# A change to a kernel

A Trainium2 kernel in raw Bass. Each change is traced through the code before it is run; then its result is given, and at the end why.

## The inputs

The reference program's inputs, by name, type and shape:

~~~text
L0_attn_x: float32 [2, 2048, 256]
L0_attn_qkv_w: float32 [256, 768]
L0_attn_qkv_b: float32 [768]
L0_attn_out_w: float32 [256, 256]
L0_attn_out_b: float32 [256]
L0_ffn_g1: float32 [256]
L0_ffn_be1: float32 [256]
L0_ffn_mix_w: float32 [256, 256]
L0_ffn_mix_b: float32 [256]
L0_ffn_g2: float32 [256]
L0_ffn_be2: float32 [256]
L0_ffn_router_w: float32 [256, 8]
L0_ffn_w1: float32 [8, 256, 1024]
L0_ffn_b1: float32 [8, 1024]
L0_ffn_w2: float32 [8, 1024, 256]
L0_ffn_b2: float32 [8, 256]
~~~

## The kernel

This version passes the check below. Parts that the changes do not touch are left out, as marked.

~~~python
import concourse.bass as bass
from concourse import mybir
from contextlib import ExitStack
F32 = mybir.dt.float32
BF16 = mybir.dt.bfloat16
I32 = mybir.dt.int32
U32 = mybir.dt.uint32
ALU = mybir.AluOpType
ACT = mybir.ActivationFunctionType
AX = mybir.AxisListType
B, S, D = 2, 2048, 256
H, HD = 16, 16
E, F = 8, 1024
P = 128
BH = B * H
T = B * S
NT = T // P
KT = S // P
QC = S // 512
KC = D // P
GT = 4
GROUPS = NT // GT
PARTS = 3
# ... lines 24 to 29 left out
QUAD = 4
UNITS = H // QUAD
REGION = T + P
ROW = D + 2
# ... lines 34 to 36 left out
SLOT_TILES = 6
# ... lines 38 to 40 left out
    def sb(self, name, shape, dtype):
        return self.stack.enter_context(self.nc.sbuf_tensor(name, shape, dtype))
    def ps(self, name, shape, dtype=F32):
        return self.stack.enter_context(self.nc.psum_tensor(name, shape, dtype))
    def sem(self, name):
        return self.stack.enter_context(self.nc.semaphore(name))
class Chain:
    def __init__(self, engine, sem, base=0):
        self.engine, self.sem, self.base, self.n = engine, sem, base, 0
# ... lines 50 to 53 left out
def constants(nc, dram, keep):
    with ExitStack() as stack:
# ... lines 56 to 62 left out
        turned = m.sem("co_turned")
        with nc.Block() as block:
# ... lines 65 to 70 left out
            def _(pe):
                pe.wait_ge(filled, 4)
                pe.wait_ge(loaded, 16)
                nc.tensor.transpose(p_b[:, :], b_in[:, :], keep["identity"][:, :]).then_inc(turned, 1)
            @block.vector
            def _(dve):
                nc.vector.memset(b_in[:, :], 0.0).then_inc(zeroed, 1)
                dve.wait_ge(turned, 1)
# ... lines 79 to 81 left out
                for tile in (keep["identity"], keep["identity16"]):
                    nc.gpsimd.memset(tile[:, :], 0.0).then_inc(filled, 1)
                pool.wait_ge(filled, 2)
                for tile in (keep["identity"], keep["identity16"]):
                    nc.gpsimd.affine_select(out=tile[:, :], in_=tile[:, :], compare_op=ALU.not_equal, fill=1.0,
                                            base=0, pattern=[[-1, P]], channel_multiplier=1).then_inc(filled, 1)
def project(nc, dram, keep, hi_all, squares, key_sum, select):
    with ExitStack() as stack:
# ... lines 90 to 122 left out
        identity, v_all = keep["identity"], keep["v_all"]
        with nc.Block() as block:
            def store_parts(sp, b, c):
                for ft in range(4):
                    sp.wait_ge(lo_ready, b * (4 * QC) + 4 * c + ft + 1 + 4)
# ... lines 128 to 134 left out
            def _(sp):
# ... lines 136 to 139 left out
                sp.sem_inc(x_turned, 4)
                for i in range(4):
                    sp.sem_inc(stored[i], 32)
# ... lines 143 to 146 left out
                with sp.Fori(0, B) as b:
                    for c in range(QC):
                        sp.wait_ge(x_turned, b * (2 * QC) + 2 * c + 4)
# ... lines 150 to 154 left out
                for i in range(4):
                    sp.wait_ge(stored[i], 32 * (GROUPS + 1))
            @block.vector
            def _(dve):
# ... lines 159 to 181 left out
                dve.sem_inc(rest_ready, 4)
                dve.sem_inc(xT_ready[1], 1)
                dve.sem_inc(v_ready, 2)
# ... lines 185 to 188 left out
                with dve.Fori(0, B) as b:
                    for c in range(QC):
                        for ft in range(4):
                            at = b * (4 * QC) + 4 * c + ft
                            dve.wait_ge(hi_ready, at + 1)
                            dve.wait_ge(lo_ready, at + 1)
# ... lines 195 to 198 left out
                        for i in range(2):
                            dve.wait_ge(v_done, b * (2 * QC) + 2 * c + i + 1)
                            dst = v_all[:, bass.ds(b * H, H), 4 * c + 2 * i:4 * c + 2 * i + 2, :]
                            nc.vector.tensor_tensor(
# ... lines 203 to 205 left out
                                .broadcast_to([P, 2, H, HD]), ALU.add).then_inc(v_ready, 1)
            @block.scalar
            def _(act):
                act.sem_inc(xT_ready[0], 1)
# ... lines 210 to 214 left out
                with act.Fori(0, B) as b:
                    for c in range(QC):
                        for ft in range(5):
                            if ft < 4:
                                at = b * (4 * QC) + 4 * c + ft
                                act.wait_ge(qk_done, at + 1)
# ... lines 221 to 224 left out
                            if ft > 0:
                                at = b * (4 * QC) + 4 * c + ft - 1
                                act.wait_ge(rest_ready, at + 1 + 4)
                                act.wait_ge(stored[ft - 1], b * (32 * QC) + 32 * c + 32)
# ... lines 229 to 232 left out
            def _(pool):
                nc.gpsimd.memset(select[:, :, :], 1.0).then_inc(filled, 1)
                for kc in range(KC):
                    pool.wait_ge(filled, 2 * kc + 1)
# ... lines 237 to 239 left out
                    pool.wait_ge(filled, 2 * kc + 2)
# ... lines 241 to 246 left out
                pool.sem_inc(lo_ready, 4)
                with pool.Fori(0, B) as b:
                    for c in range(QC):
                        for ft in range(4):
                            pool.wait_ge(mid_ready, b * (4 * QC) + 4 * c + ft + 1)
# ... lines 252 to 256 left out
            def _(pe):
# ... lines 258 to 261 left out
                def turn_x(u, pairs, g):
                    pe.wait_ge(loaded_x[u], pairs * 16 + 16)
                    for kc in range(KC):
                        pe.wait_ge(xT_ready[kc], g + 1)
# ... lines 266 to 271 left out
                with pe.Fori(0, B) as b:
                    for c in range(QC):
                        for kc in range(KC):
                            pe.wait_ge(xT_ready[kc], b * QC + c + 2)
                        for ft in range(4):
                            pe.wait_ge(rest_ready, b * (4 * QC) + 4 * c + ft + 1)
# ... lines 278 to 282 left out
                        for i in range(2):
                            pe.wait_ge(v_ready, b * (2 * QC) + 2 * c + i + 1)
# ... lines 285 to 298 left out
def maxima(nc, dram, keep):
    with ExitStack() as stack:
# ... lines 301 to 308 left out
        turned = m.sb("mx_turned", [PARTS * KT, P], BF16)
# ... lines 310 to 319 left out
        with nc.Block() as block:
            @block.sync
            def _(sp):
                wide = sp.value_load(keep["wide"][0:1, 0:1], min_val=0, max_val=P)
                with sp.If(wide > 0):
                    sp.sem_inc(stored, 16)
                    sp.sem_inc(parts_turned, 1)
                    with sp.Fori(0, BH) as bh:
# ... lines 328 to 330 left out
                        sp.dma_start(dram["negmax"][bass.ds(bh, 1), :, :].rearrange("o t (a n) -> (o t a) n", n=P),
                                     turned[:, :]).then_inc(stored, 16)
                    sp.wait_ge(stored, 16 * (BH + 1))
            @block.tensor
            def _(pe):
                wide = pe.value_load(keep["wide"][0:1, 0:1], min_val=0, max_val=P)
                with pe.If(wide > 0):
                    with pe.Fori(0, BH) as bh:
                        pe.wait_ge(loaded, (bh + 1) * (16 * 12))
                        for qt in range(KT):
                            if qt >= 2:
                                pe.wait_ge(reduced, bh * KT + qt - 1)
# ... lines 343 to 352 left out
            def _(dve):
                wide = dve.value_load(keep["wide"][0:1, 0:1], min_val=0, max_val=P)
                with dve.If(wide > 0):
                    nc.vector.memset(columns[:, :], 0.0)
                    with dve.Fori(0, BH) as bh:
                        steps = Chain(dve, split, bh * 4)
                        for qt in range(KT):
                            dve.wait_ge(scored, bh * KT + qt + 1)
                            nc.vector.tensor_reduce(negmax[:, qt:qt + 1], p_s[qt % 2][:, :], AX.X, ALU.max, negate=True
                                                    ).then_inc(reduced, 1)
                        dve.wait_ge(reduced, bh * KT + KT)
# ... lines 364 to 371 left out
                        nc.vector.tensor_copy(turned[:, :], p_turn[0:PARTS * KT, :]).then_inc(row_ready, 1)
def bounds(nc, dram, keep, hi_all, squares, key_sum, select):
    with ExitStack() as stack:
# ... lines 375 to 399 left out
        with nc.Block() as block:
# ... lines 401 to 414 left out
            def _(pe):
                def per_head(dst, b, weights, moving, sem):
# ... lines 417 to 465 left out
def inverse_root(dve, steps, out, var, w):
    v, half, y = dve, w["half"], out
# ... lines 468 to 483 left out
        last = dve.bn_stats(w["stats"][:, a, :], inp[:, a, :])
# ... lines 485 to 500 left out
        last = dve.tensor_scalar(out[:, a, :], inp[:, a, :], w["rstd"][:, a:a + 1], w["shift"][:, a:a + 1],
                                 ALU.mult, ALU.add)
    steps.then(last)
def norm_scratch(m, name, tiles=GT):
    w = {"stats": m.sb(name + "_stats", [P, tiles, 6], F32),
         "bits": m.sb(name + "_bits", [P, tiles], I32)}
    for n in ("var", "apart", "mean2", "rstd", "shift", "half", "t"):
        w[n] = m.sb(f"{name}_{n}", [P, tiles], F32)
    return {n: t[tuple(slice(None) for _ in t.shape)] for n, t in w.items()}
def load_k(sp, dram, keep, b, q):
    for n, part in enumerate(K_ORDER):
        src = dram["qk"][1][part, (b * H + q * QUAD) * HD:(b * H + (q + 1) * QUAD) * HD, :]
        sp.dma_start(keep["k_rows"][n * HD:(n + 1) * HD, quad(q), :],
                     src.rearrange("(h w) n -> w h n", w=HD)).then_inc(keep["loaded_k"][q], 16)
def attend_route_experts(nc, dram, keep):
    PAIR = 2
    BUFFERS = 3
    NG = KT * QUAD // PAIR
    RING = 6
    NB = UNITS * NG
# ... lines 521 to 531 stand in the diff
        k_rows = keep["k_rows"]
        probs_at = BH * KT * HD
        q_at = probs_at + RING * PAIR * 512
        probs = keep["w2_place"][:, probs_at:q_at].rearrange("p (r n) -> p r n", r=RING)
        q_rows = [keep["w2_place"][:, q_at + u * 1024:q_at + (u + 1) * 1024].bitcast(BF16)
# ... lines 537 to 544 stand in the diff
        out_w = m.sb("rt_out_w", [P, KC, D], F32)
        mix_w = m.sb("rt_mix_w", [P, KC, D], F32)
        router_w = m.sb("rt_router_w", [P, KC, E], F32)
# ... lines 548 to 550 left out
        norm1 = m.sb("rt_norm1", [P, GT, D], F32)
        total = m.sb("rt_total", [P, GT, D], F32)
        x2 = m.sb("rt_x2", [P, GT, D], F32)
        sent_rows = m.sb("rt_sent_rows", [P, 2, GT, ROW], F32)
        turned = m.sb("rt_turned", [P, KC, 512], F32)
# ... lines 556 to 584 left out
        W1_RING = 3
        XR = SLOT_TILES
# ... lines 587 to 598 left out
        rows_now = v_one[0][:, :, :, :].rearrange("p h a w -> p (h a w)")[:, 0:XR * ROW].rearrange("p (r n) -> p r n", r=XR)
# ... lines 600 to 605 left out
        v_copied = m.sem("at_v_copied")
        scored = m.sem("at_scored")
# ... lines 608 to 614 stand in the diff
        loaded_x = m.sem("rt_loaded_x")
        constants_ready = m.sem("rt_constants_ready")
# ... lines 617 to 637 left out
        loaded_w1 = [m.sem(f"ex_loaded_w1_{u}") for u in range(W1_RING)]
        loaded_rows = [m.sem(f"ex_loaded_rows{r}") for r in range(XR)]
# ... lines 640 to 650 left out
        identity = keep["identity"]
        STEPS = 3 * LN_STEPS + 19
# ... lines 653 to 660 stand in the diff
        def held_before(n):
            earlier = [m for m in range(n) if slot(m) == slot(n)]
            return earlier[-1] if earlier else max(m for m in range(NB) if slot(m) == slot(n)) - NB
        def rounds_reading(n):
            before = 0 if n >= 0 else NR
            n = n % NB
            return (n // NG) * KT + n % NG // PAIR + 1 - before
# ... lines 668 to 671 left out
                return {2: (0,), 3: (1,)}.get(g, ())
            return (g // PAIR,) if g % PAIR else ()
# ... lines 674 to 680 stand in the diff
                def load_q(b, c, q, unit):
                    u = q % 2
                    sp.wait_ge(scored, unit * NG + NG)
                    cols = bass.ds(c * 512, 512)
                    for n, part in enumerate(Q_ORDER):
                        src = dram["qk"][0][part, (b * H + q * QUAD) * HD:(b * H + (q + 1) * QUAD) * HD, cols]
                        sp.dma_start(q_rows[u][n * HD:(n + 1) * HD, :, :],
                                     src.rearrange("(h w) n -> w h n", w=HD)).then_inc(loaded_q[u], 16)
# ... lines 689 to 694 stand in the diff
                                 ).then_inc(loaded_x, 16)
# ... lines 696 to 699 left out
                sp.sem_inc(scored, 2 * NG)
# ... lines 701 to 707 left out
                for dst, src in ((out_w, "out_w"), (mix_w, "mix_w"), (router_w, "router_w")):
                    sp.dma_start(dst[:, :, :], dram[src].rearrange("(s p) n -> p s n", p=P)).then_inc(loaded_w, 16)
                for name in rows:
# ... lines 711 to 726 stand in the diff
                    sp.dma_start(w2[:, e, :, :], dram["w2"][e].rearrange("(s p) n -> p s n", p=P)
                                 ).then_inc(loaded_w2, 16)
                def load_rows(i, r):
                    row = sp.value_load(keep["tile_row"][0:1, bass.ds(i, 1)], min_val=0, max_val=E * REGION - P)
                    if not (isinstance(i, int) and i < XR):
                        sp.wait_ge(added, i * 16 - XR * 16 + 16)
                    sp.dma_start(rows_now[:, r, :], dram["rows_in"][bass.ds(row, P), :]).then_inc(loaded_rows[r], 16)
                def load_w1(i, u):
                    e = sp.value_load(keep["tile_expert"][0:1, bass.ds(i, 1)], min_val=0, max_val=E - 1)
                    src = dram["w1"][bass.ds(e, 1), :, :].rearrange("o (s p) n -> p (o s) n", p=P)
                    if not (isinstance(i, int) and i < W1_RING):
                        sp.wait_ge(hidden, i * 2 - W1_RING * 2 + 2)
                    sp.dma_start(w1_now[u][:, :, :], src).then_inc(loaded_w1[u], 16)
# ... lines 740 to 752 stand in the diff
                sp.wait_ge(scored, 2 * NG + LAST * NB + 2 * NG)
                load_w2(2)
                load_w2(3)
                keep_sum(LAST - 1)
                sp.wait_ge(planned, 1)
                sp.wait_ge(v_copied, GROUPS * UNITS)
                load_w1(0, 0)
                load_w1(1, 1)
# ... lines 761 to 766 stand in the diff
                    load_rows(r, r)
                sp.wait_ge(scored, 2 * NG + LAST * NB + NB)
# ... lines 769 to 781 stand in the diff
                for e in range(E):
                    end = sp.value_load(keep["ends"][0:1, e:e + 1], min_val=0, max_val=E * REGION - P)
# ... lines 784 to 791 stand in the diff
                with sp.Fori(EARLY_TURNS, TURNS - 1) as turn:
                    load_turn(turn, XR)
                load_turn(TURNS - 1, TILES - (TURNS - 1) * XR)
            @block.gpsimd
            def _(pool):
                def copy_v(unit, heads):
                    pool.wait_ge(weighed, unit * KT + KT)
                    nc.gpsimd.tensor_copy(v_one[heads[1] % 2][:, :, :, 0:HD],
                                          v_all[:, bass.ds(heads[0] * H + heads[1] * QUAD, QUAD), :, :]
                                          ).then_inc(v_copied, 1)
                def route(i, q):
# ... lines 803 to 820 left out
                    if q == 3:
# ... lines 822 to 830 left out
                        pool.sem_inc(sent, 1)
# ... lines 832 to 848 left out
                pool.sem_inc(weighed, LEAD)
# ... lines 850 to 854 left out
                pool.sem_inc(kept, 1)
                pool.sem_inc(sent, 1)
                pool.sem_inc(x_biased, 1)
                pool.sem_inc(kept_stored, 16)
# ... lines 859 to 887 left out
                def send_last(k):
                    if k == 0:
                        pool.wait_ge(placed, LAST + 1)
# ... lines 891 to 898 left out
                for turn in range(TAIL_TURNS + 1):
                    for r in range(XR):
# ... lines 901 to 904 left out
                        if i == SEND_AFTER + GT:
                            pool.wait_ge(scattered, GROUPS * (16 * 2 * GT))
                            pool.sem_inc(sent, 1)
                with pool.Fori(TAIL_TURNS + 1, EARLY_TURNS) as turn:
                    for r in range(XR):
                        finish(turn * XR + r, r)
                pool.wait_ge(planned, 2)
                pool.wait_ge(kept_stored, 16 * (GROUPS + 1))
                with pool.Fori(EARLY_TURNS, TURNS - 1) as turn:
                    for r in range(XR):
                        finish(turn * XR + r, r)
                for i in range((TURNS - 1) * XR, TILES):
                    finish(i, i % XR)
                pool.wait_ge(added, TILES * 16)
            @block.scalar
            def _(act):
                def exponentials(i, routed):
                    for n in range(NB):
                        act.wait_ge(scored, i * NB + scored_before(n) + 2 * NG)
# ... lines 924 to 930 stand in the diff
                    nc.scalar.activation(prob[:, :, :], logit[:, :, :], ACT.Exp).then_inc(router_exp, 1)
# ... lines 932 to 962 left out
                act.sem_inc(h_ready, 4)
                act.sem_inc(y_scaled, 2)
# ... lines 965 to 984 left out
            def _(pe):
                def score(i, n):
                    q, g = n // NG, n % NG
                    if g == 0 or n == 2:
                        pe.wait_ge(loaded_k[q], (i // QC) * (16 * 6) + 16 * (6 if q == 0 else 7))
                        pe.wait_ge(loaded_q[q % 2], i * (2 * 16 * 7) + (q // 2 + 1) * (16 * 7))
                    for s in range(PAIR):
                        kt, h = (g * PAIR + s) // QUAD, (g * PAIR + s) % QUAD
# ... lines 993 to 997 left out
                def weigh(i, q, kt):
                    if kt == 0:
                        pe.wait_ge(v_copied, i * UNITS + q + 1)
                        pe.wait_ge(o_copied, i * UNITS + q + 1)
                    for h in range(QUAD):
                        g, s = (kt * QUAD + h) // PAIR, (kt * QUAD + h) % PAIR
                        last = nc.tensor.matmul(p_o[32 * h:32 * h + 32, :], v_one[q % 2][:, h, kt, :],
# ... lines 1005 to 1017 stand in the diff
                        last = nc.tensor.transpose(small[:, a * P:(a + 1) * P], src[:, a, kc * P:(kc + 1) * P],
                                                   keep["identity"][:, :])
                    last.then_inc(small_done, 1)
                def quarters(out, weights, moving, start, stop, lone=False):
                    for j in range(0, P, 32):
# ... lines 1023 to 1035 stand in the diff
                        last.then_inc(small_done, 1)
                    return int(done)
                def count(i, job):
                    pe.wait_ge(both_ready, i + 1)
                    pe.wait_ge(small_read, job + 1)
                    quarters(small[:, 0:GT * E], lower, both[:, :, :], True, True)
# ... lines 1042 to 1072 stand in the diff
                    return 1
                def attend(i, routed, is_last, job):
                    for n in range(NB):
# ... lines 1076 to 1078 left out
                        elif not is_last:
                            score(i + 1, FIRST[n + BUFFERS - NB])
# ... lines 1081 to 1092 stand in the diff
                pe.sem_inc(o_copied, 1)
                pe.sem_inc(small_read, 1)
                for n in FIRST:
                    score(0, n)
# ... lines 1097 to 1103 stand in the diff
                    if not (isinstance(i, int) and i == 0):
                        pe.wait_ge(xT_ready, i)
                    for kc in range(KC):
                        last = nc.tensor.transpose(p_x[:, kc, :], rows_now[:, r, kc * P:(kc + 1) * P], identity[:, :])
                    last.then_inc(x_turned, 1)
                def hide(turn, r, i):
                    u, slot = r % 2, r % W1_RING
                    pe.wait_ge(xT_ready, i + 1)
                    pe.wait_ge(loaded_w1[slot], turn * (16 * (XR // W1_RING)) + 16 * (r // W1_RING) + 16)
                    pe.wait_ge(h_ready, i * 2 + 2)
                    for fc in range(FC):
                        for kc in range(KC):
                            last = nc.tensor.matmul(p_h[u][:, fc, :], w1_now[slot][:, kc, fc * P:(fc + 1) * P],
                                                    xT[:, u, kc, :], start=(kc == 0), stop=(kc == KC - 1))
# ... lines 1118 to 1130 left out
                def tile(turn, r, left, between=None):
                    i = turn * XR + r
                    if left > 1:
                        hide(turn + (r + 1) // XR, (r + 1) % XR, i + 1)
                    if between:
                        between(2 * i + 1)
                    if left > 3:
                        turn_x(turn + (r + 3) // XR, (r + 3) % XR, i + 3)
                    reduce(r, i)
# ... lines 1140 to 1152 stand in the diff
                route_last(0)
                turn_x(0, 2, 2)
                pe.wait_ge(loaded_w2, 16 * E)
                for lap in range(TAIL_TURNS):
                    for r in range(XR):
                        tile(lap, r, TILES, route_last)
                with pe.Fori(TAIL_TURNS, EARLY_TURNS) as lap:
                    for r in range(XR):
                        tile(lap, r, TILES)
                pe.wait_ge(planned, 2)
                with pe.Fori(EARLY_TURNS, TURNS - 1) as lap:
                    for r in range(XR):
                        tile(lap, r, TILES)
                for i in range((TURNS - 1) * XR, TILES):
                    tile(TURNS - 1, i % XR, TILES - i)
            @block.vector
            def _(dve):
                v = nc.vector
                class Job:
                    def __init__(self, first):
                        self.first, self.n = first, 0
                    def arrived(self):
# ... lines 1175 to 1193 stand in the diff
                        v.tensor_copy(turned[:, kc, :], small[:, :]).then_inc(small_read, 1)
                    def add_total(out, half):
                        job.arrived()
# ... lines 1197 to 1214 stand in the diff
                                    ).then_inc(norm1_ready, 1)
                    if not beside:
                        dve.wait_ge(norm1_ready, i + 1)
                        v.tensor_tensor(total[:, :, :], x1[:, :, :], norm1[:, :, :], ALU.add).then_inc(total_ready, 1)
                        dve.wait_ge(total_ready, i * 2 + 1)
                        v.tensor_tensor(total[:, :, :], total[:, :, :], spread("mix_b"), ALU.add
                                        ).then_inc(total_ready, 1)
                    turned_half(0)
# ... lines 1223 to 1235 stand in the diff
                    layer_norm(v, steps, sent_rows[:, 0, :, 0:D], x2, w)
                    steps.then(v.tensor_tensor(norm1[:, :, :], sent_rows[:, 0, :, 0:D], spread("g2"), ALU.mult))
                    v.tensor_tensor(sent_rows[:, 0, :, 0:D], norm1[:, :, :], spread("be2"), ALU.add
                                    ).then_inc(norm2_ready, 1)
                    if not beside:
                        v.tensor_tensor(sent_rows[:, 1, :, 0:D], norm1[:, :, :], spread("be2"), ALU.add
                                        ).then_inc(doubled, 1)
                    turned_half(0)
                    turned_half(1)
                    job.arrived()
                    logits = small[:, 0:GT * E].rearrange("p (a e) -> p a e", a=GT)
                    steps.then(v.tensor_reduce(lmax[:, :], logits, AX.X, ALU.max))
                    steps.then(v.tensor_tensor(logit[:, :, :], logits,
                                               lmax[:, :].unsqueeze(2).broadcast_to([P, GT, E]), ALU.subtract))
                    dve.sem_inc(shifted, 1)
                    dve.sem_inc(small_read, 1)
# ... lines 1252 to 1267 left out
                    for n in range(2):
                        last = v.tensor_tensor(chosen[:, n, :, :],
                                               iota_e[:, :].unsqueeze(1).broadcast_to([P, GT, E]),
                                               top_f[:, n, :].unsqueeze(2).broadcast_to([P, GT, E]),
                                               ALU.is_equal)
                    steps.then(last)
                    v.tensor_tensor(both[:, :, :], chosen[:, 0, :, :], chosen[:, 1, :, :], ALU.add
                                    ).then_inc(both_ready, 1)
# ... lines 1276 to 1283 stand in the diff
                        v.tensor_tensor(place[:, a, :], counts[:, 0, a, :], carry[:, :], ALU.add)
                        steps.then(v.tensor_tensor(carry[:, :], carry[:, :], counts[:, 1, a, :], ALU.add))
                    dve.sem_inc(small_read, 1)
                    for n in range(2):
                        last = v.tensor_tensor(picked[:, n, :, :], chosen[:, n, :, :], place[:, :, :], ALU.mult)
# ... lines 1289 to 1293 left out
                    v.memset(v_one[u][:, :, :, HD:], 1.0).then_inc(v_ones, 1)
                dve.wait_ge(constants_ready, 8)
# ... lines 1296 to 1324 stand in the diff
    iota_e = scratch["iota_e"]
    count, tiles_i, tiles = scratch["count"], scratch["tiles_i"], scratch["tiles"]
    steps.then(v.scalar_tensor_tensor(count[:, :], iota_e[:, :], -float(REGION), carry[:, :], ALU.mult, ALU.add))
    steps.then(v.tensor_scalar(tiles_i[:, :], count[:, :], float(up), None, ALU.add))
    steps.then(v.tensor_scalar(tiles_i[:, :], tiles_i[:, :], 7, None, ALU.logical_shift_right))
    steps.then(v.tensor_copy(tiles[:, :], tiles_i[:, :]))
def running_sum(v, steps, scratch):
    tiles, cum, cum2 = scratch["tiles"], scratch["cum"], scratch["cum2"]
    steps.then(v.tensor_copy(cum[:, :], tiles[:, :]))
# ... lines 1334 to 1338 left out
def find_experts(v, steps, cum, scratch, out):
    passed, row, iota_t = scratch["passed"], scratch["row"], scratch["iota_t"]
# ... lines 1341 to 1344 left out
def add_jumps(v, steps, jump, scratch):
    passed, row, iota_t = scratch["passed"], scratch["row"], scratch["iota_t"]
# ... lines 1347 to 1350 left out
def plan_early(nc, dve, steps, carry, keep, scratch, planned):
    v = nc.vector
    count, tiles, used, row = (scratch[n] for n in ("count", "tiles", "used", "row"))
# ... lines 1354 to 1361 left out
    v.tensor_copy(keep["tile_row"][:, 0:EARLY], row[:, :]).then_inc(planned, 1)
def plan_rest(nc, dve, steps, carry, keep, scratch, ended, planned):
    v = nc.vector
    count, tiles, used, row = (scratch[n] for n in ("count", "tiles", "used", "row"))
# ... lines 1366 to 1380 left out
def combine(nc, dram):
    HALF = NT // 2
# ... lines 1383 to 1385 left out
    with ExitStack() as stack:
# ... lines 1387 to 1399 left out
        with nc.Block() as block:
# ... lines 1401 to 1416 left out
            def _(dve):
                v = nc.vector
                steps = Chain(dve, step)
                for half in range(2):
                    tiles = total[:, half * HALF:(half + 1) * HALF, :]
                    for g in range(HALF // GT):
                        dve.wait_ge(loaded[half * HALF // GT + g], 16)
# ... lines 1424 to 1433 left out
            def _(act):
                for half in range(2):
                    tiles = total[:, half * HALF:(half + 1) * HALF, :]
                    act.wait_ge(step, STEPS * (half + 1))
# ... lines 1438 to 1446 left out
        keep = {
            "identity": m.sb("identity", [P, P], F32),
            "identity16": m.sb("identity16", [P, P], BF16),
            "ends": m.sb("ends", [P, E], I32),
            "tile_expert": m.sb("tile_expert", [P, TILES], I32),
            "tile_row": m.sb("tile_row", [P, TILES], I32),
# ... lines 1453 to 1504 left out
~~~

## The check

Each version is built for the chip and then run in the instruction-level simulator with its race detector on. The run must end, and the outputs must be finite and agree with the reference within bounds. A version can fail by a data race, a semaphore race, a deadlock, NaN or inf, wrong values, a read of memory that it has not written, or a refusal by the build. The simulator fills memory that was never written with NaN and refuses most reads of bytes that still belong to an earlier tile. The race detector takes semaphore waits and drains, with what follows from them, as order. Queue order serves between TensorE's matmuls and transposes, except in the row-tile case below; on another engine it does not order a compute instruction's write after an earlier compute instruction's read, whatever the distance. It also counts as data races, when nothing orders them, two engines on one PSUM bank and 32-partition quadrant, reads included; two matmuls from different row tiles of one tiling mode into one bank and quadrant; and two Pool instructions in which different Q7 cores both read or both write the same 16 partitions, the cores being counted from each operand's start partition. A wait on an engine's compute instruction covers its earlier compute instructions. Most reads of SBUF or PSUM bytes last written under another tensor's name are refused, padding included.

## Change 1, to the kernel above

~~~diff
--- before.py
+++ after.py
@@ -521,11 +521,13 @@
     NR = UNITS * KT
     LEAD = 2 * KT
     FIRST = (2, 0, 1)
-    JOBS0, JOBS = UNITS - 1, 16
-    TURN_OUT_AT = 6
-    OUT_AT = {24: (0, 0), 26: (0, 2), 30: (1, 0), 32: (1, 2)}
-    MIX_AT = {60: (0, 0), 62: (0, 2), 64: (1, 0), 68: (1, 2)}
-    ROUTER_AT = {90: 0, 92: 4}
+    JOBS = 10
+    OUT_AT = {14: (0, 0), 16: (0, 2), 18: (1, 0), 20: (1, 2)}
+    NORM_AT = {48: 0, 52: 1}
+    MIX_AT = {56: (0, 0), 58: (0, 2), 60: (1, 0), 62: (1, 2)}
+    SENT_AT = {80: 0, 84: 1}
+    ROUTER_AT = {88: 0, 90: 4}
+    COUNT_AT = 114
     assert NB % RING == 2 and NB % BUFFERS == 2
     with ExitStack() as stack:
         m = Mem(nc, stack)
@@ -537,8 +539,8 @@
                   .rearrange("p (h n) -> p h n", h=QUAD) for u in range(2)]
         v_one = [m.sb(f"at_v{u}", [P, QUAD, KT, 2 * HD], F32) for u in range(2)]
         o_sb = [m.sb(f"at_o{u}", [P, 512], F32) for u in range(2)]
-        rden = m.sb("at_rden", [P, GT, QUAD], F32)
-        attn = m.sb("at_attn", [P, GT, D], F32)
+        den = m.sb("at_den", [P, 512], F32)
+        heads_T = m.sb("at_heads_T", [P, KC, 512], F32)
         p_s = [m.ps(f"at_s{i}", [P, PAIR * 512]) for i in range(BUFFERS)]
         p_o = m.ps("at_po", [P, 512])
         small = m.ps("at_small", [P, 512])
@@ -608,7 +610,9 @@
         exp_done = m.sem("at_exp_done")
         weighed = m.sem("at_weighed")
         o_copied = m.sem("at_o_copied")
-        rden_ready = m.sem("at_rden_ready")
+        den_ready = m.sem("at_den_ready")
+        o_normed = m.sem("at_o_normed")
+        repacked = [m.sem(f"at_repacked{u}") for u in range(2)]
         small_done = m.sem("at_small_done")
         small_read = m.sem("at_small_read")
         loaded_w = m.sem("rt_loaded_w")
@@ -653,8 +657,8 @@
         LAST = GROUPS - 1
         EARLY_TURNS, TURNS = EARLY // XR, -(-TILES // XR)
         TAIL_TURNS = 3
-        TAIL_AT = {0: (12,), 1: (18,), 2: (24, 26), 3: (30, 32), 9: (52,), 10: (58,), 11: (60, 62), 12: (64, 68),
-                   17: (82,), 18: (86,), 19: (90, 92), 26: (118,)}
+        TAIL_AT = {2: (14, 16), 3: (18, 20), 9: (48,), 10: (52,), 11: (56, 58), 12: (60, 62),
+                   17: (80,), 18: (84,), 19: (88, 90), 26: (114,)}
         ROUTER_AFTER, SEND_AFTER = 10, 15
         def slot(n):
             return n % RING if n < NB - 2 else n % RING + 2
@@ -674,7 +678,7 @@
         def spread(name):
             return rows[name][:, :].unsqueeze(1).broadcast_to([P, GT, D])
         def first_job(i):
-            return (i - 1) * JOBS + JOBS0
+            return (i - 1) * JOBS
         with nc.Block() as block:
             @block.sync
             def _(sp):
@@ -689,6 +693,17 @@
                     sp.dma_start(q_rows[u][ROWS:ROWS_M, :, :],
                                  dram["negmax"][b * H + q * QUAD:b * H + (q + 1) * QUAD, :, cols]
                                  .rearrange("h t n -> t h n")).then_inc(loaded_q[u], 16)
+                def repack(unit):
+                    if isinstance(unit, int) and unit < 0:
+                        return
+                    i, q = unit // UNITS, unit % UNITS
+                    sp.wait_ge(o_normed, unit + 1)
+                    if i:
+                        sp.wait_ge(small_done, (i - 1) * JOBS + 2)
+                    for h in range(QUAD):
+                        row = (q % 2) * QUAD * HD + h * HD
+                        sp.dma_start(heads_T[row:row + HD, q // 2, :], o_sb[q % 2][2 * HD * h:2 * HD * h + HD, :]
+                                     ).then_inc(repacked[q % 2], 16)
                 def load_x(i):
                     sp.wait_ge(x_biased, i + 1)
                     sp.dma_start(x_in[:, :, :], x_rows[bass.ds(i * 512, 512), :].rearrange("(a p) n -> p a n", p=P)
@@ -711,16 +726,19 @@
                     sp.dma_start(rows[name][:, :], dram[name].partition_broadcast(P)).then_inc(loaded_w, 16)
                 for q in range(2, UNITS):
                     load_q(0, 0, q, q)
+                    repack(q - 2)
                 load_x(0)
-                with sp.Fori(1, QC) as c:
+                for c in range(1, QC):
                     for q in range(UNITS):
                         load_q(0, c, q, c * UNITS + q)
+                        repack(c * UNITS + q - 2)
                     load_x(c)
                     keep_sum(c - 1)
                 for q in range(UNITS):
                     sp.wait_ge(scored, 2 * NG + (QC - 1) * NB + (q + 1) * NG)
                     load_k(sp, dram, keep, 1, q)
                     load_q(1, 0, q, QC * UNITS + q)
+                    repack(QC * UNITS + q - 2)
                 load_x(QC)
                 keep_sum(QC - 1)
                 def load_w2(e):
@@ -740,13 +758,15 @@
                 sp.wait_ge(v_copied, QC * UNITS)
                 load_w2(E - 2)
                 load_w2(E - 1)
-                with sp.Fori(1, QC - 1) as c:
+                for c in range(1, QC - 1):
                     for q in range(UNITS):
                         load_q(1, c, q, (c + QC) * UNITS + q)
+                        repack((c + QC) * UNITS + q - 2)
                     load_x(c + QC)
                     keep_sum(c + QC - 1)
                 for q in range(UNITS):
                     load_q(1, QC - 1, q, LAST * UNITS + q)
+                    repack(LAST * UNITS + q - 2)
                 load_x(LAST)
                 load_w2(0)
                 load_w2(1)
@@ -761,6 +781,7 @@
                 sp.wait_ge(scored, 2 * NG + LAST * NB + 3 * NG)
                 load_w2(4)
                 load_w2(5)
+                repack(GROUPS * UNITS - 2)
                 sp.wait_ge(sent, EARLY_GROUPS + 1)
                 sp.wait_ge(weighed, LAST * NR + 3 * KT + LEAD)
                 for r in range(XR):
@@ -769,13 +790,14 @@
                 load_w1(2, 2)
                 sp.wait_ge(weighed, GROUPS * NR + LEAD)
                 sp.dma_start(b2[:, :, :], dram["b2"].partition_broadcast(P)).then_inc(loaded_b2, 16)
+                repack(GROUPS * UNITS - 1)
                 for r in range(W1_RING, XR):
                     load_w1(r, r % W1_RING)
                 def load_turn(turn, tiles):
                     for r in range(tiles):
+                        load_w1(turn * XR + r, r % W1_RING)
                         load_rows(turn * XR + r, r)
-                        load_w1(turn * XR + r, r % W1_RING)
-                with sp.Fori(1, TAIL_TURNS + 1) as turn:
+                with sp.Fori(1, EARLY_TURNS) as turn:
                     load_turn(turn, XR)
                 keep_sum(LAST)
                 sp.wait_ge(ended, 1)
@@ -784,8 +806,6 @@
                     sp.dma_start(dram["rows_in"][bass.ds(end, P), 0:D], zero_rows[:, :]).then_inc(padded, 16)
                     sp.dma_start(dram["rows_in"][bass.ds(end, P), D:ROW], pad_home[:, e, :].bitcast(F32)
                                  ).then_inc(padded, 16)
-                with sp.Fori(TAIL_TURNS + 1, EARLY_TURNS) as turn:
-                    load_turn(turn, XR)
                 sp.wait_ge(padded, 32 * E)
                 sp.wait_ge(sent, GROUPS + 1)
                 sp.wait_ge(planned, 2)
@@ -924,7 +944,7 @@
                         act.wait_ge(weighed, i * NR + rounds_reading(held_before(n)) + LEAD)
                         nc.scalar.activation(probs[:, slot(n), :], p_s[n % BUFFERS][:, :], ACT.Exp
                                              ).then_inc(exp_done, 1)
-                        if routed and n == 100:
+                        if routed and n == 96:
                             router(i - 1)
                 def router(i):
                     act.wait_ge(shifted, i + 1)
@@ -1005,13 +1025,6 @@
                                                 probs[:, slot(q * NG + g), s * 512:(s + 1) * 512],
                                                 start=(kt == 0), stop=(kt == KT - 1))
                     last.then_inc(weighed, 1)
-                def turn_out(i, q, job):
-                    pe.wait_ge(o_copied, i * UNITS + q + 2)
-                    pe.wait_ge(small_read, job + 1)
-                    for a in range(GT):
-                        last = nc.tensor.transpose(small[:, a * P:(a + 1) * P], o_sb[q % 2][:, a * P:(a + 1) * P],
-                                                   keep["identity"][:, :])
-                    last.then_inc(small_done, 1)
                 def turn(src, kc, job):
                     pe.wait_ge(small_read, job + 1)
                     for a in range(GT):
@@ -1023,13 +1036,13 @@
                         last = nc.tensor.matmul(out[j:j + 32, :], weights[:, j:j + 32], moving,
                                                 start=start, stop=stop, skip_group_check=lone)
                     return last
-                def product(weights, tiles, width, job, pieces):
+                def product(weights, moved, tiles, width, job, pieces):
                     for piece in pieces:
                         n, kc = piece // KC, piece % KC
                         a = tiles[n]
                         if piece == 0:
                             pe.wait_ge(small_read, job + 1)
-                        last = quarters(small[:, n * width:(n + 1) * width], turned[:, kc, a * P:(a + 1) * P],
+                        last = quarters(small[:, n * width:(n + 1) * width], moved[:, kc, a * P:(a + 1) * P],
                                         weights[:, kc, :], kc == 0, kc == KC - 1)
                     done = pieces[-1] == len(tiles) * KC - 1
                     if done:
@@ -1042,31 +1055,25 @@
                     quarters(small[:, GT * E:2 * GT * E], ones, both[:, :, :], True, True, lone=True
                              ).then_inc(small_done, 1)
                 def route(i, at, job):
-                    if at == 12:
-                        pe.wait_ge(rden_ready, i * (2 * UNITS) + 2 * UNITS)
-                        turn(attn, 0, job)
-                    elif at == 18:
-                        turn(attn, 1, job)
-                    elif at in OUT_AT:
+                    if at in OUT_AT:
                         half, first = OUT_AT[at]
-                        return product(out_w, (2 * half, 2 * half + 1), D, job, (first, first + 1))
-                    elif at == 52:
+                        if first == 0:
+                            for u in range(2):
+                                pe.wait_ge(repacked[u], (i + 1) * UNITS * (8 * QUAD))
+                        return product(out_w, heads_T, (2 * half, 2 * half + 1), D, job, (first, first + 1))
+                    elif at in NORM_AT:
                         pe.wait_ge(norm1_ready, i + 1)
-                        turn(norm1, 0, job)
-                    elif at == 58:
-                        turn(norm1, 1, job)
+                        turn(norm1, NORM_AT[at], job)
                     elif at in MIX_AT:
                         half, first = MIX_AT[at]
-                        return product(mix_w, (2 * half, 2 * half + 1), D, job, (first, first + 1))
-                    elif at == 82:
+                        return product(mix_w, turned, (2 * half, 2 * half + 1), D, job, (first, first + 1))
+                    elif at in SENT_AT:
                         pe.wait_ge(norm2_ready, i + 1)
-                        turn(sent_rows[:, 0, :, 0:D], 0, job)
-                    elif at == 86:
-                        turn(sent_rows[:, 0, :, 0:D], 1, job)
+                        turn(sent_rows[:, 0, :, 0:D], SENT_AT[at], job)
                     elif at in ROUTER_AT:
                         first = ROUTER_AT[at]
-                        return product(router_w, range(GT), E, job, range(first, first + 4))
-                    elif at == 118:
+                        return product(router_w, turned, range(GT), E, job, range(first, first + 4))
+                    elif at == COUNT_AT:
                         count(i, job)
                     else:
                         return 0
@@ -1081,12 +1088,6 @@
                         q, g = n // NG, n % NG
                         for kt in rounds_at(g):
                             weigh(i, q, kt)
-                        if q > 0 and g == TURN_OUT_AT:
-                            turn_out(i, q - 1, job)
-                            job = job + 1
-                        if q == 0 and g == TURN_OUT_AT and routed:
-                            turn_out(i - 1, UNITS - 1, job)
-                            job = job + 1
                         if routed:
                             job = job + route(i - 1, n, job)
                     return job
@@ -1097,7 +1098,7 @@
                 attend(0, False, False, 0)
                 pe.wait_ge(loaded_w, 16 * 9)
                 pe.wait_ge(constants_ready, 8)
-                for i in range(1, GROUPS - 1):
+                with pe.Fori(1, GROUPS - 1) as i:
                     attend(i, True, False, first_job(i))
                 def turn_x(turn, r, i):
                     pe.wait_ge(loaded_rows[r], turn * 16 + 16)
@@ -1140,13 +1141,13 @@
                     if between:
                         between(2 * i + 2)
                 job = attend(LAST, True, True, first_job(LAST))
-                turn_out(LAST, UNITS - 1, job)
-                routed_job = [job + 1]
+                routed_job = [job]
                 def route_last(point):
                     for at in TAIL_AT.get(point, ()):
                         routed_job[0] += route(LAST, at, routed_job[0])
                 pe.wait_ge(planned, 1)
                 pe.sem_inc(y_done, 2)
+                pe.wait_ge(o_copied, GROUPS * UNITS + 1)
                 turn_x(0, 0, 0)
                 turn_x(0, 1, 1)
                 hide(0, 0, 0)
@@ -1175,19 +1176,19 @@
                         dve.wait_ge(small_done, self.first + self.n + 1)
                         self.n += 1
                 def copy_out(i, q):
-                    dve.wait_ge(weighed, i * NR + (q + 1) * KT + LEAD)
+                    unit = i * UNITS + q
+                    dve.wait_ge(weighed, unit * KT + KT + LEAD)
+                    if unit >= 2:
+                        dve.wait_ge(repacked[q % 2], unit // 2 * (16 * QUAD))
                     v.tensor_copy(o_sb[q % 2][:, :], p_o[:, :]).then_inc(o_copied, 1)
-                def divide(i, q, job):
-                    job.arrived()
-                    out = small[:, :].rearrange("p (a h w) -> p a h w", a=GT, h=QUAD)
-                    v.reciprocal(rden[:, :, :], out[:, :, :, HD]).then_inc(rden_ready, 1)
-                    dve.wait_ge(rden_ready, i * (2 * UNITS) + 2 * q + 1)
-                    v.tensor_tensor(attn[:, :, q * QUAD * HD:(q + 1) * QUAD * HD]
-                                    .rearrange("p a (h w) -> p a h w", w=HD), out[:, :, :, 0:HD],
-                                    rden[:, :, :].unsqueeze(3).broadcast_to([P, GT, QUAD, HD]), ALU.mult
-                                    ).then_inc(rden_ready, 1)
-                    dve.wait_ge(rden_ready, i * (2 * UNITS) + 2 * q + 2)
-                    dve.sem_inc(small_read, 1)
+                    dve.wait_ge(o_copied, unit + 2)
+                    if unit:
+                        dve.wait_ge(o_normed, unit)
+                    v.stream_shuffle(den[:, :], o_sb[q % 2][:, :], [HD] * 32).then_inc(den_ready, 1)
+                    dve.wait_ge(den_ready, 2 * unit + 1)
+                    v.reciprocal(den[:, :], den[:, :]).then_inc(den_ready, 1)
+                    dve.wait_ge(den_ready, 2 * unit + 2)
+                    v.tensor_tensor(o_sb[q % 2][:, :], o_sb[q % 2][:, :], den[:, :], ALU.mult).then_inc(o_normed, 1)
                 def route(i, steps, job, beside):
                     def turned_half(kc):
                         job.arrived()
@@ -1197,18 +1198,14 @@
                         tiles = slice(2 * half, 2 * half + 2)
                         v.tensor_tensor(out[:, tiles, :], small[:, :].rearrange("p (a n) -> p a n", a=2),
                                         total[:, tiles, :], ALU.add).then_inc(small_read, 1)
-                    turned_half(0)
-                    turned_half(1)
                     dve.wait_ge(x_biased, i + 2)
                     dve.wait_ge(kept, i + 1)
                     add_total(x1, 0)
-                    if beside:
-                        copy_out(i + 1, 0)
                     add_total(x1, 1)
                     dve.wait_ge(small_read, job.first + job.n + 1)
                     layer_norm(v, steps, x1, x1, w)
                     if beside:
-                        divide(i + 1, 0, job)
+                        copy_out(i + 1, 0)
                     layer_norm(v, steps, norm1, x1, w)
                     steps.then(v.tensor_tensor(norm1[:, :, :], norm1[:, :, :], spread("g1"), ALU.mult))
                     v.tensor_tensor(norm1[:, :, :], norm1[:, :, :], spread("be1"), ALU.add
@@ -1223,13 +1220,11 @@
                     turned_half(1)
                     dve.wait_ge(total_ready, i * 2 + 2)
                     add_total(x2, 0)
-                    if beside:
-                        copy_out(i + 1, 1)
                     add_total(x2, 1)
                     dve.wait_ge(small_read, job.first + job.n + 1)
                     dve.sem_inc(x2_ready, 1)
                     if beside:
-                        divide(i + 1, 1, job)
+                        copy_out(i + 1, 1)
                     else:
                         v.tensor_tensor(total[:, :, :], x1[:, :, :], x2[:, :, :], ALU.add).then_inc(kept, 1)
                     dve.wait_ge(sent, i + 1)
@@ -1276,8 +1271,6 @@
                     v.tensor_copy(sent_rows[:, :, :, D + 1], top[:, :, 0:2].rearrange("p a n -> p n a"))
                     steps.then(v.tensor_copy(sent_rows[:, :, :, :].bitcast(I32)[:, :, :, D], home[:, :, :]))
                     steps.then(v.tensor_scalar(home[:, :, :], home[:, :, :], float(512), None, ALU.add))
-                    if beside:
-                        divide(i + 1, 2, job)
                     job.arrived()
                     counts = small[:, 0:2 * GT * E].rearrange("p (n a e) -> p n a e", n=2, a=GT)
                     for a in range(GT):
@@ -1296,29 +1289,24 @@
                 v.tensor_scalar(carry[:, :], iota_e[:, :], float(REGION), None, ALU.mult).then_inc(carry_ready, 1)
                 dve.wait_ge(carry_ready, 1)
                 dve.sem_inc(doubled, 1)
-                job = Job(0)
                 for q in range(UNITS - 1):
                     copy_out(0, q)
-                    divide(0, q, job)
                 dve.wait_ge(loaded_w, 16 * 9)
                 for i in range(1, LAST):
                     job = Job(first_job(i))
                     steps = Chain(dve, step, (i - 1) * STEPS)
                     copy_out(i - 1, UNITS - 1)
-                    divide(i - 1, UNITS - 1, job)
                     route(i - 1, steps, job, True)
                     assert job.n == JOBS and steps.n == STEPS, (job.n, steps.n)
                 job = Job(first_job(LAST))
                 steps = Chain(dve, step, (LAST - 1) * STEPS)
                 copy_out(LAST - 1, UNITS - 1)
-                divide(LAST - 1, UNITS - 1, job)
                 making = Chain(dve, made)
                 plan_early(nc, dve, making, carry, keep, scratch, planned)
                 route(LAST - 1, steps, job, True)
                 job = Job(first_job(GROUPS))
                 steps = Chain(dve, step, LAST * STEPS)
                 copy_out(LAST, UNITS - 1)
-                divide(LAST, UNITS - 1, job)
                 route(LAST, steps, job, False)
                 plan_rest(nc, dve, making, carry, keep, scratch, ended, planned)
 def count_tiles(v, steps, carry, scratch, up):
~~~

### Trace

1. The hunks in order.
- Constants: JOBS 16 becomes 10, new position tables are added, and JOBS0 and TURN_OUT_AT go.
- SBUF: `rden` and `attn` become `den` and `heads_T`.
- Semaphores: `rden_ready` goes; `den_ready`, `o_normed` and `repacked[2]` arrive.
- TAIL_AT and first_job are renumbered.
- SP: `repack` copies `o_sb` into `heads_T`. Some Fori loops become Python loops, load_turn issues w1 before rows, and keep_sum(LAST) moves behind all early turns.
- ACT: the router moves from n == 100 to 96.
- PE: turn_out goes, `product` takes its moved operand, route uses the tables, attend runs under Fori, and a wait on `o_copied` stands before the tail.
- DVE: copy_out normalises; divide and two turned_half calls go.

2. Sizes: GROUPS=8, UNITS=4, NG=32, NB=128, KT=16, NR=64, LAST=7. `rden` took 64 bytes and `attn` 4096 per partition; `den` takes 2048 and `heads_T` 4096. Growth is 1984 bytes. The total cannot be formed from the printed lines.

3. Does the shuffle pick the denominator? p_o rows 32h to 32h+31 come from `v_one[..., 2*HD]`; `v.memset(v_one[u][:, :, :, HD:], 1.0)` makes rows 32h+16 to 32h+31 the sums. Mask `[HD] * 32` takes row 16 of each 32-partition quadrant for all 32 rows. Multiplying by its reciprocal leaves normalised values in rows 32h to 32h+15. All operands are fp32 in SBUF starting at partition 0, so the Vector quadrant hazard in the Trainium skill's VectorE page does not arise.

4. Same-engine order on DVE. Copy then shuffle: `dve.wait_ge(o_copied, unit + 2)`; with PE's initial 1, unit 0 gives 2. Shuffle overwriting `den`, which the previous multiply read: `dve.wait_ge(o_normed, unit)`. Reciprocal waits 2*unit+1 and the multiply waits 2*unit+2. At unit 31 these are 33, 31, 63, 64. Every edge has a wait.

5. Does the DMA put heads in the right place? Feature q*64+h*16+w must sit at chunk q//2, row (q%2)*64+h*16+w. `row = (q % 2) * QUAD * HD + h * HD` and `q // 2` give that; for q=3, h=3 it is chunk 1, rows 112 to 127. The weights use `(s p) n -> p s n`, which agrees. The 512 columns are tokens and `a * P` selects a tile. Step 3's sum rows are not copied.

6. Counts on `repacked`: four DMAs of 16 give 64 per unit, two units per parity per group, 128. PE waits `(i + 1) * UNITS * (8 * QUAD)`: 128 for group 0, 1024 for group 7. copy_out waits unit//2*64: units 2 and 3 wait for 64, unit 31 for 960. Could a later unit's partial increments meet an earlier wait, the shared-semaphore danger the DMA page of the Trainium skill describes? The next DMA of that parity follows `o_normed` of unit+2, whose copy waited for the full 64. It cannot.

7. Reads and overwrites of `heads_T`: repack in group i waits small_done >= (i-1)*10+2. Jobs for group i-1 start at (i-1)*10 and the OUT products are the first two, at n=14/16 and 18/20. For i=1 the wait is 2, for i=7 it is 62. Both readers are done. The source read waits `o_normed, unit + 1`.

8. Job arithmetic: OUT 2, NORM 2, MIX 2, SENT 2, ROUTER 1, COUNT 1 make 10. DVE's small_read increments are two adds, two turns, two adds, two turns, logits, counts: also 10. After x1, `job.first + job.n + 1` is first+3, with PE's initial 1 included. The last attend ends at job 70 and first_job(8)=70, matching `routed_job = [job]`. Units repacked: 0,1; 2 to 13; 14 to 17; 18 to 25; 26 to 29; then 30 and 31. None is missed or doubled.

9. Can SP's blocking order deadlock? Middle group i: load_q(q=2), repack(4i), load_q(q=3), repack(4i+1). Unit 4i finishes weighing at n=31; copy_out(i,0) needs OUT jobs at n<=20, and the next weigh that needs it is n=34. load_q for q=3 is needed by scoring near n=93, after repack(4i). copy_out(i,1) follows MIX, n<=62, and unit 1 finishing at n=63; PE needs it at n=66. For OUT at n=14, repack(4i-1) follows load_q(q=1), which needs only units through 4i-1 scored. At the batch boundary, repack(15) stands before load_k(1,2); it needs attend(3) finished, and that needs only q=0 K and Q for its lookahead. No cycle.

10. ACT at n=96 waits for `shifted`. ROUTER is issued at n=90, ahead of any weighing that needs exponential 97. copy_out(i,2) stands in lines left out; unit 2 ends at n=95, whose exponentials precede the router. The position is compatible with either printed side of the omission.

11. Tail: `pe.wait_ge(o_copied, GROUPS * UNITS + 1)` is 33, the value the removed turn_out waited for, so p_o is drained before p_x is written. OUT comes at point 2 and waits 1024; SP issues repack(31) after rows and w1 slots 0 to 2, which tiles 0 and 1 use, and before load_w1(3). No cycle. COUNT at point 26 precedes SEND_AFTER's tile 15; ROUTER at 19 precedes the completion of tile 10.

12. Swapped load_turn: load_w1(6) waits hidden>=8 (tiles 0 to 3), and hide(3) is issued in tile 2. load_rows(6) waits added>=16, tile 0. turn_x(6) comes in tile 3. This advances. keep_sum(LAST) moving later is awaited by `kept_stored, 16 * (GROUPS + 1)`, which Pool reaches only after its early turns, and SP's early loads need only `added` from those turns. `ended` and `planned` 2 are not awaited earlier in the printed lines.

13. PE under Fori: job becomes an expression, and route returns Python integers, so control flow stays static. `(i // QC)` in score now divides a loop value. Whether the builder takes that is not shown; the Trainium skill does not say. Left-out lines could also still name `attn` or `rden`; no printed line does.

14. Weighing: no race, wrong count or cycle was found. The riskiest new access is the repack DMA into `heads_T` beside PE's OUT reads; `sp.wait_ge(small_done, (i - 1) * JOBS + 2)` closes one side and the `repacked` wait the other. What remains is build risk, from `i // QC` and the 1984 bytes. The forecast is a pass.

Verdict before the run: it passes the check (chance of passing: 70 in 100).

### Result

The version passed the check. It also gave the right result on a Trainium2 chip.

## Why change 1 passed

A near version failed with a semaphore race:

~~~text
SemaphoreRace: DVE (I-21708) waits for semaphore $161 at_repacked >= 1920, which can be met by SP (I-2595) (incremented it to 1872), SP (I-2596) (incremented it to 1888), SP (I-2597) (incremented it to 1904), SP (I-2598) (incremented it to 1920) and also by SP (I-2643) (incremented it to 1936), SP (I-2644) (incremented it to 1952), SP (I-2645) (incremented it to 1968), SP (I-2646) (incremented it to 1984): on hardware the wait may pass after either.
~~~

From that version to this one:

~~~diff
--- before.py
+++ after.py
@@ -613,5 +613,5 @@
         den_ready = m.sem("at_den_ready")
         o_normed = m.sem("at_o_normed")
-        repacked = m.sem("at_repacked")
+        repacked = [m.sem(f"at_repacked{u}") for u in range(2)]
         small_done = m.sem("at_small_done")
         small_read = m.sem("at_small_read")
@@ -704,5 +704,5 @@
                         row = (q % 2) * QUAD * HD + h * HD
                         sp.dma_start(heads_T[row:row + HD, q // 2, :], o_sb[q % 2][2 * HD * h:2 * HD * h + HD, :]
-                                     ).then_inc(repacked, 16)
+                                     ).then_inc(repacked[q % 2], 16)
                 def load_x(i):
                     sp.wait_ge(x_biased, i + 1)
@@ -1059,5 +1059,6 @@
                         half, first = OUT_AT[at]
                         if first == 0:
-                            pe.wait_ge(repacked, (i + 1) * UNITS * (16 * QUAD))
+                            for u in range(2):
+                                pe.wait_ge(repacked[u], (i + 1) * UNITS * (8 * QUAD))
                         return product(out_w, heads_T, (2 * half, 2 * half + 1), D, job, (first, first + 1))
                     elif at in NORM_AT:
@@ -1179,5 +1180,5 @@
                     dve.wait_ge(weighed, unit * KT + KT + LEAD)
                     if unit >= 2:
-                        dve.wait_ge(repacked, (unit - 1) * (16 * QUAD))
+                        dve.wait_ge(repacked[q % 2], unit // 2 * (16 * QUAD))
                     v.tensor_copy(o_sb[q % 2][:, :], p_o[:, :]).then_inc(o_copied, 1)
                     dve.wait_ge(o_copied, unit + 2)
~~~

The change could most easily have broken where DVE reuses an `o_sb` half while SP's copies out of it may still be in flight. `dve.wait_ge(repacked[q % 2], unit // 2 * (16 * QUAD))` guards that reuse. Unit 31 waits for 960 on `repacked[1]`, the 64 of each of the fifteen odd units 1 to 29. The next increments of that semaphore come from unit 31's own repack, behind `sp.wait_ge(o_normed, unit + 1)`, and so after this wait.

The near version counted both halves on one semaphore. Its DVE wait of 1920 is 30 × 64, so it belongs to unit 31 and means units 0 to 29. I-2595 to I-2598 (1872 to 1920) are by that count unit 29's four DMAs, and I-2643 to I-2646 (1936 to 1984) unit 30's. Repack 30 waits for `o_normed` 31 and for `small_done` 62, the OUT products of group 6; neither needs unit 29's copies, since `copy_out` of unit 30 had waited for 29 × 64 = 1856, units 0 to 28. Both repacks could then be in flight, and unit 30's increments could fill the count for unit 29's.

The deciding rule is in the message and in the Trainium skill's DMA page: when two DMAs in flight share one semaphore, a wait that counts only the earlier can pass before it has landed.

The trace in hindsight. The forecast was right. Step 6 decided it: it asked whether a later repack's increments could meet an earlier wait, and closed this by parity; 64 per unit, 128 per group and parity, 960 for unit 31 and 1024 for the last PE wait all recount. Step 7 adds the `small_done` wait that keeps the next group's repack behind the OUT reads.



The pass settles step 13's doubts about `i // QC` under `Fori` and about leftover names, and step 2's about space. Step 10 rested partly on left-out lines, the place of `copy_out(i, 2)`; the pass supports it. The result on the chip was right as well.

To carry over. When DMAs from two alternating buffers are counted by semaphore, check at each reuse wait whether a DMA of the other buffer that the wait does not count can be issued before the awaited one lands; if so, give each buffer its own semaphore and its own count, or order that DMA after the wait or after the awaited one's increments.
